# A change to a kernel

A Trainium2 kernel in raw Bass for eight cores. Each change is traced through the code before it is run; then its result is given, and at the end why.

## The inputs

From the reference program:

~~~python
kernel_name = 'mk_cond_seq_d1_seqx_r2_6d04ed'
~~~

The reference program's inputs, by name, type and shape, before any split over the cores:

~~~text
x: float32 [16, 512, 512]
cond_1024: float32 [16, 512]
L0_cond_ln1_w: float32 [512]
L0_cond_ln1_b: float32 [512]
L0_cond_ln2_w: float32 [512]
L0_cond_ln2_b: float32 [512]
L0_cond_wq: float32 [512, 512]
L0_cond_bq: float32 [512]
L0_cond_wk: float32 [512, 512]
L0_cond_bk: float32 [512]
L0_cond_wv: float32 [512, 512]
L0_cond_bv: float32 [512]
L0_cond_wo: float32 [512, 512]
L0_cond_bo: float32 [512]
L0_cond_wt_attn: float32 [512, 1024]
L0_cond_bt_attn: float32 [1024]
L0_cond_wt_ffn: float32 [512, 1024]
L0_cond_bt_ffn: float32 [1024]
L0_cond_w1: float32 [512, 2048]
L0_cond_b1: float32 [2048]
L0_cond_w2: float32 [2048, 512]
L0_cond_b2: float32 [512]
~~~

## The kernel

This version passes the check below. Parts that the changes do not touch are left out, as marked.

~~~python
from contextlib import ExitStack
import concourse.bass as bass
from concourse import mybir
ALU = mybir.AluOpType
ACT = mybir.ActivationFunctionType
AX = mybir.AxisListType
F32 = mybir.dt.float32
F32R = mybir.dt.float32r
P = 128
HI, LO = 0, 1
PASSES = [(HI, HI), (HI, LO), (LO, HI)]
Q_LO, Q_HI, K_HI, K_LO = range(4)
STACK_PARTS = [slice(Q_HI, K_HI + 1), slice(Q_LO, K_HI + 1, 2), slice(Q_HI, K_LO + 1, 2)]
EPS = 1e-5
DMA = 16
VECS = ("ln1_w", "ln1_b", "ln2_w", "ln2_b", "bq", "bk", "bv", "bt_attn", "bt_ffn", "b1")
def r(ap):
    return ap.bitcast(F32R)
def wait(eng, sem, value):
    if value > 0:
        eng.wait_ge(sem, value)
def conditioned_layer(nc, x, condT_in, vecs, wq, wk, wv, wo, bo, wt_attn, wt_ffn, w1, w2, b2, out):
    NB, T, D = x.shape
    KF = w1.shape[0]
    HD = 32
    NH = D // HD
    TT = T // P
    KD = D // P
    HG = P // HD
    NG = NH // HG
    RING = 8
    SUB = 4
    VW = 2 * HD + 1
    HALF = D // 2
    SCALE = float(HD) ** -0.5
# ... lines 36 to 42 left out
    place = [(nc.sbuf_base + 63) // 64 * 64]
    def at(name, shape, offset):
        return nc.alloc_sbuf_tensor_at(name, shape, F32, offset=offset)
    def take(n_bytes):
        offset = place[0]
        place[0] += (n_bytes + 63) // 64 * 64
        assert place[0] <= nc.sbuf_usable_end
        return offset
    def sb(name, shape):
        n = 4
        for s in shape[1:]:
            n *= s
        return at(name, shape, take(n))
    ident = sb("ident", [P, P])
# ... lines 57 to 69 left out
    xnT_place = take(2 * KD * T * 4)
    xnT = at("xnT", [P, 2, KD, T], xnT_place)
    staging = sb("staging", [P, 4, T])
# ... lines 73 to 75 left out
    W_BYTES, FRING, RAW = 2 * KD * D * 4, 5, 4
    AHEAD = 3
# ... lines 78 to 85 left out
    TILE = T * 4
    p_place, pf_place, halves_place, attnT_place = take(8 * TILE), take(4 * TILE), take(4 * TILE), take(8 * TILE)
    p_hi = at("p_hi", [P, 4, T], p_place)
    p_lo = at("p_lo", [P, 4, T], p_place + 4 * TILE)
    p_full = at("p_full", [P, 4, T], pf_place)
    u_place = take(2 * TILE)
    u_sb = at("u_sb", [VW, 2, T], u_place)
    rows = at("rows", [P, 2, T], u_place)
    ROW = 96
    halves = at("halves", [P, 2, 2, T], halves_place)
    third_halves = at("third_halves", [P, 2, T], qkv_place + (FRING - 1) * 2 * D * 4)
    attnT = at("attnT", [P, 2, NG, T], attnT_place)
    wt_raw = [[at(f"wt_raw_attn{h}", [P, KD, D], p_place + h * 4 * TILE) for h in range(2)],
              [at(f"wt_raw_ffn{h}", [P, KD, D], xnT_place + (1 - h) * 4 * TILE) for h in range(2)]]
    w_raw = {"k": at("w_raw_k", [P, 2, KD, HALF], pf_place), "q": at("w_raw_q", [P, 2, KD, HALF], halves_place),
             "v": at("w_raw_v", [P, 2, KD, HALF], xnT_place), "o": at("w_raw_o", [P, 2, KD, HALF], p_place + 4 * TILE)}
    t_rows = [[at(f"t_rows_attn{h}", [NB, D], attnT_place + h * TILE) for h in range(2)], [xt, xt]]
    staging_second = at("staging_second", [P, 4, T], xnT_place + 4 * TILE)
    sums = sb("sums", [HG * 16, T // 16])
    recips = sb("recips", [HG * 16, 3, T // 16])
# ... lines 106 to 108 left out
    stack_place = take(2 * RING * T * 4)
    stack = at("stack", [P, 2, RING, T], stack_place)
    xt_second = at("xt_second", [P, T], stack_place)
    f_mod = at("f_mod", [P, KD, T], stack_place)
# ... lines 113 to 117 left out
    with ExitStack() as whole:
        def sem(name):
            return whole.enter_context(nc.semaphore(name))
        st_pair, s_pair = (whole.enter_context(nc.psum_tensor(f"{name}_pair", [P, 2, 512], F32)) for name in ("st", "s"))
        ps = [pair[:, e, :] for pair in (st_pair, s_pair) for e in range(2)]
        ps += [whole.enter_context(nc.psum_tensor(f"ps{i}", [P, 512], F32)) for i in range(4, 8)]
        ST, S, G, TR, U = ps[0:2], ps[2:4], ps[4:6], ps[6], ps[7]
        ACC, HB, TB = ps[0:4], ps[4:6], ps[6:8]
# ... lines 126 to 130 left out
        t_ready, t_copied, t_turned = sem("t_ready"), sem("t_copied"), sem("t_turned")
# ... lines 132 to 137 left out
        qk_ready, qk_hi, qk_lo = sem("qk_ready"), sem("qk_hi"), sem("qk_lo")
        stack_landed = [sem(f"stack_landed{i}") for i in range(RING)]
# ... lines 140 to 161 left out
        W_PIECES = [("k", 0), ("q", 0), ("v", 0), ("k", 1), ("q", 1), ("v", 1), ("o", 0), ("o", 1)]
        W_FIRST = 2
        W_SPLIT_AT = {36: ("v", 0), 41: ("k", 1), 45: ("q", 1), 46: ("v", 1), 51: ("o", 0), 54: ("o", 1)}
        def whole_slot(t):
            return [SUB * t + s for s in range(SUB)]
        UNITS = [("k", 0, 2, whole_slot(0)), ("q", 0, 2, whole_slot(1)), ("v", 0, 2, whole_slot(2)),
                 ("k", 0, 3, whole_slot(3)), ("q", 0, 3, whole_slot(4)), ("v", 0, 3, whole_slot(5)),
                 ("o", -1, 0, [24, 25, 27]), ("o", -1, 1, [28, 30, 31]), ("o", -1, 2, [33, 34, 36]),
                 ("o", -1, 3, [37, 38, 40]), ("k", 1, 0, whole_slot(9)), ("q", 1, 0, whole_slot(10)),
                 ("v", 1, 0, whole_slot(11)), ("k", 1, 1, whole_slot(12)), ("q", 1, 1, whole_slot(13)),
                 ("v", 1, 1, [55, 57, 59, 60])]
        SPREAD = [[0, 1, 3, 4], [5, 6, 8, 9], [11, 12, 14, 15], [16, 17, 18, 19], [20, 22, 23, 24], [26, 28, 30, 31]]
        FIRST = {("v", 0): [44, 44, 45, 45], ("k", 1): [46] * SUB, ("q", 1): [48, 48, 50, 51], ("v", 1): [52, 53, 54, 55]}
        def unit_slots(b, i):
            kind, _, n, slots = UNITS[i]
            if b == 0 and i < len(SPREAD):
                return SPREAD[i]
            return FIRST.get((kind, n), slots) if b == -1 else slots
        def evacuated_at(b, i):
            kind, rel, n, _ = UNITS[i]
            if b == -1 and n == 1 and kind in "kq":
                return 47 if kind == "k" else 52
            if (kind, rel, n) == ("k", 1, 1):
                return 53
            if (kind, rel, n) == ("k", 0, 3) and b:
                return 18
            return unit_slots(b, i)[-1] + 1
        TURNS = sorted([(36 if t == 8 else SUB * t + 1, "neg", (t + 2) // NH, (t + 2) % NH // 2) for t in range(0, NH, 2)]
# ... lines 190 to 192 left out
        ATTN_AT = [{37: (0, 0), 51: (0, 1)}, {3: (-1, 2), 18: (-1, 3), 47: (0, 0), 54: (0, 1)}]
        RECIP_AT = {23: (0, 0), 39: (0, 1), 55: (0, 2), 7: (-1, 3)}
        STACK_LATE = {45: [(1, 0)], 47: [(1, 1)], 48: [(1, 2)], 49: [(1, 3)], 57: [(1, 4)], 58: [(1, 5)], 60: [(1, 6)]}
        STACK_AT = {-1: {45: [(1, 0)], 47: [(1, 1)], 48: [(1, 2)], 49: [(1, 3)],
                         54: [(1, 4)], 56: [(1, 5)], 60: [(1, 6)], 62: [(1, 7)]},
                    0: STACK_LATE | {12: [(0, 8)], 13: [(0, 9)], 14: [(0, 10)], 16: [(0, 11)],
                                     26: [(0, 12)], 27: [(0, 13)], 29: [(0, 14)], 32: [(0, 15)]},
                    1: {0: [(0, 7)], 10: [(0, 8)], 11: [(0, 9)], 13: [(0, 10)], 16: [(0, 11)],
                        26: [(0, 12)], 27: [(0, 13)], 29: [(0, 14)], 32: [(0, 15)]}}
        WARM_UP = 10
        BIAS_AT = {9: 0, 10: 1}
        STEPS = NB * KF
        FIRST_PIECES = 2 * AHEAD
        FW_LOAD_AT = {40: 0, 41: 1, 42: 2, 43: 3, 53: 4, 60: 5, 61: 6}
        FW_SPLIT_AT = {52: 0, 57: 2, 58: 1, 60: 3, 62: 4}
        FIRST_ORDER = [0, 2, 1, 3, 4, 5]
        UP_AT = {55: (0, [0]), 56: (0, [1]), 57: (0, [2]), 59: (0, [3]),
                 60: (1, [0]), 61: (1, [1]), 62: (1, [2]), 63: (1, [3])}
        F_LAG = 1
        ATTN_STEP, RECIP_STEP, SPREAD_STEP = {1: 2, 3: 3}, 1, 2
        O_STEP = {4 + n: n for n in range(TT)}
        RES_STEP = {5 + n: n for n in range(TT)}
        STATS_STEP = {6 + n: n for n in range(TT)}
        TURN_STEP = {10 + f: f for f in range(KD)}
        DONE_STEP = {KF + 1: 0, STEPS: 1}
        WT_LOAD_AT = {(-1, 50): 1, (0, 5): 0}
        CONDITION_AT = {(-1, 58): (1, 0), (-1, 59): (1, 1), (-1, 61): (1, 2), (-1, 62): (1, 3),
                        (0, 10): (0, 0), (0, 11): (0, 1), (0, 12): (0, 2), (0, 13): (0, 3)}
        T_COPY_AT, T_TURN_AT, MODULATION_AT = {(-1, 63): 1, (0, 14): 0}, {(0, 2): 1, (0, 15): 0}, {(0, 3): "scale", (0, 16): "shift"}
        T_BANKS = [[ps[4], ps[5]], [TR, U]]
        MOD_BANK = [[ps[7][:, 0:KD * NB], ps[6][:, 0:KD * NB]], [TR[:, 0:KD * NB]] * 2]
        POOL_KT = [(), ()]
        ADD_HALVES_AT = {27: (0, 0), 43: (0, 1), 59: (0, 2), 11: (-1, 3)}
        MOMENTS_AT, ROWS_AT = 15, {16: 0, 17: 1, 19: 2, 20: 3}
        RESID_AT = {3: 0, 7: 1, 13: 2, 17: 3}
        MOMENTS2_AT, ROWS2_AT = 44, [47, 47, 48, 48]
        UNMAXED = NH * NB - 4
        def halves_for(bb, g):
            return third_halves if (bb, g) == (NB - 1, 2) else halves[:, g % 2]
        def f_bank(f):
            return TR if f % 2 == 0 else G[1]
        def staging_for(bb, g):
            return staging_second if (bb, g) == (0, 1) else staging
        def s_banks(bb, pair):
            first = bb == 0 and pair < SUB * HG // 2
            return (ST, st_pair) if first and pair % 2 == 0 else (S, s_pair)
        def u_bank(head):
            return S[0] if head >= UNMAXED and head % 2 == 0 else U
        def splits_on_pool(n):
            return n % SUB in POOL_KT[n // 64]
        def pair_split(eng, m):
            wait(eng, split_dve, m + 1)
            wait(eng, split_pool, sum(splits_on_pool(n) for n in range(2 * m + 2)))
        def unit_index(kind, b, n):
            if kind in "qk":
                return 2 * KD * b + 2 * n + (kind == "q")
            return 4 * b + n
        def bank_freed(b, i):
            freed = {"k": qk_lo, "q": qk_lo, "v": v_lo, "o": res_done}
            j, back = i - 2, 0
            while True:
                if j < 0:
                    j, back = j + len(UNITS), back + 1
                kind, rel, n, _ = UNITS[j]
                if b - back < -1:
                    return freed[kind], 0
                if not 0 <= b - back + rel < NB:
                    j -= 2
                    continue
                return freed[kind], unit_index(kind, b - back + rel, n) + 1
# ... lines 263 to 275 left out
        def passes(one_pass):
            for b in range(-1, NB):
                one_pass(b, {rel for rel in (-1, 0, 1) if 0 <= b + rel < NB})
        def lagging(tau, lag):
            u = tau - lag
            return (0 if u >= 0 else -1), (u % 64) // SUB, u % SUB
        def weights_split(eng, n, h):
            i = W_PIECES.index((n, h))
            if i < W_FIRST:
                eng.wait_ge(w_lo_first, i + 1)
            else:
                eng.wait_ge(w_lo_done, i + 1 - W_FIRST)
        def first_order(part):
            early = [(part, j) for j, (a, _) in enumerate(PASSES) if a == HI]
            late = [(k, j) for k in range(KD) for j, (a, _) in enumerate(PASSES) if a == LO]
            return early + late * (part == KD - 1)
        def fw_split(eng, j):
            if j < FIRST_PIECES:
                wait(eng, fw_lo_first, FIRST_ORDER.index(j) + 1)
            else:
                wait(eng, fw_lo, j + 1 - FIRST_PIECES)
        def fw_piece(j):
            i, words = j // 2, raw[:, j % RAW, :]
            if j % 2 == 0:
                return w1_ring[:, i % FRING, HI], w1_ring[:, i % FRING, LO], words.rearrange("p (k n) -> p k n", k=KD)
            return w2_ring[:, i % FRING, HI], w2_ring[:, i % FRING, LO], words
        def w_piece(n, h):
            c = slice(h * HALF, (h + 1) * HALF)
            return w_at[n][:, HI, :, c], w_at[n][:, LO, :, c], w_raw[n][:, h]
        def out_projection(pe, bank, n, part):
            for m in range(4 * part, 4 * part + 4):
                g, j = m // 3, m % 3
                a, c = PASSES[j]
                last = pe.matmul(bank[:], r(attnT[:, a, g, n * P:(n + 1) * P]), r(w_o[:, c, g, :]),
                                 start=(m == 0), stop=(m == 11))
            return last
        def downs(eng, n):
            if n <= 0:
                return
            b, c = divmod(n, KF)
            if c == 0:
                wait(eng, acc_ready, TT * b)
            else:
                wait(eng, down_done, (KF - 1) * b + c)
        with nc.Block() as block:
            @block.tensor
            def _(pe):
                def condition(i, h, k):
                    if k % 2 == 0:
                        pe.wait_ge(wt_landed[i][h][k // 2], DMA)
                    last = pe.matmul(T_BANKS[i][h][0:NB, :], condT[:, k, :], wt_raw[i][h][:, k, :],
                                     start=(k == 0), stop=(k == KD - 1))
                    if k == KD - 1:
                        last.then_inc(t_ready, 1)
                def turn_condition(i, h):
                    pe.wait_ge(t_copied, 2 * i + 2 - h)
                    for k in range(KD):
                        last = pe.transpose(MOD_BANK[i][h][:, k * NB:(k + 1) * NB], t_rows[i][h][0:NB, k * P:(k + 1) * P],
                                            ident[0:NB, 0:NB])
                    last.then_inc(t_turned, 1)
                def project(b, i, part):
                    kind, rel, n, subs = UNITS[i]
                    bank, bb = G[i % 2], b + rel
                    if part == 0:
                        wait(pe, *bank_freed(b, i))
                        if (bb, n) == (0, 0) and kind in "qk":
                            pe.wait_ge(w_hi_done, W_PIECES.index((kind, 0)) + 1)
                        elif bb == 0:
                            for h in ((0, 1) if kind == "o" else (n // 2,)):
                                weights_split(pe, kind, h)
                    if kind in "qk":
                        if kind == "k" and n == 0:
                            wait(pe, xn_lo, KD * bb + part + 1)
                        order = [(k, j) for k, j in first_order(part)] if (bb, n) == (0, 0) else [(part, j) for j in range(3)]
                        for k, j in order:
                            a, c = PASSES[j]
                            if (bb, n, k, a) == (0, 0, 0, LO):
                                weights_split(pe, kind, 0)
                            last = pe.matmul(bank[:], r(w_at[kind][:, a, k, n * P:(n + 1) * P]),
                                             r(lnT[bb][:, c, k, :]), start=(part == 0 and (k, j) == order[0]),
                                             stop=(part == KD - 1 and (k, j) == order[-1]))
                        if part == KD - 1:
                            last.then_inc(qk_ready, 1)
                    elif kind == "v":
                        half, tile = n // 2, 2 * (n % 2) + part // 2
                        o = bank[:, (part // 2) * HALF:(part // 2 + 1) * HALF]
                        for k in (2 * (part % 2), 2 * (part % 2) + 1):
                            for j, (a, c) in enumerate(PASSES):
                                last = pe.matmul(o, r(lnT[bb][:, a, k, tile * P:(tile + 1) * P]),
                                                 r(w_at["v"][:, c, k, half * HALF:(half + 1) * HALF]),
# ... lines 366 to 374 left out
                def attend(b, live, tau):
                    rel, h, kt0 = lagging(tau, 4)
                    for kt in (kt0, kt0 + 1) if rel in live else ():
                        n = 64 * (b + rel) + SUB * h + kt
                        pair_split(pe, n // 2)
                        if n == 0:
                            wait(pe, mod_done, 1)
                            wait(pe, t_copied, 3)
                        if kt == 0:
                            last_heads = NH * (b + rel) + h >= UNMAXED
# ... lines 385 to 391 left out
                        pe.matmul(u_bank(NH * (b + rel) + h)[0:VW, :], r(v_op[:, kt, h, :]), r(p_lo[:, kt, :]),
                                  start=False, stop=(kt == TT - 1)).then_inc(av_done, 1)
                def up(i, parts=range(KD)):
                    b, c = i // KF, i % KF
                    if parts[0] == 0:
# ... lines 397 to 401 left out
                        fw_split(pe, 2 * i)
                    for k in parts:
                        if c == 0:
                            wait(pe, fn_lo, KD * b + k + 1)
                        for j, (a, d) in enumerate(PASSES):
                            last = pe.matmul(HB[i % 2][:], r(w1_ring[:, i % FRING, a, k, :]), r(fnT[b][:, d, k, :]),
                                             start=(k == 0 and j == 0), stop=(k == KD - 1 and j == 2))
                    if parts[-1] == KD - 1:
                        last.then_inc(h_ready, 1)
                def spread_recips(bb, g):
                    wait(pe, recip_row_landed, 2 * DMA * (NG * bb + g + 1))
                    pe.matmul(TR[:], r(head_ones[ROW:ROW + 2 * HG, :]), r(rows[ROW:ROW + 2 * HG, 1, :]),
                              start=True, stop=True).then_inc(recip_spread, 1)
                def one_pass(b, live):
                    if b == 0:
                        pe.wait_ge(ones_done, 2)
                        pe.wait_ge(head_ones_step, 4)
                    for tau in range(64):
                        t, s = tau // SUB, tau % SUB
                        if 0 in live and tau % 2 == 0:
# ... lines 422 to 426 left out
                            for e in range(2):
                                pe.matmul(ST[e][:], r(stack[0:97, 1, t % RING, (s + e) * P:(s + e + 1) * P]),
                                          r(stack[0:97, 0, t % RING, :]), start=True, stop=True).then_inc(st_ready, 1)
                        if tau % 2 == 0:
                            attend(b, live, tau)
                        rel, h = (t + 4) // NH, (t + 4) % NH
                        if rel in live and tau % 2 == 0:
                            pair = (SUB * h + s) // 2
                            wait(pe, max_done, 32 * (b + rel) + pair - (b == -1))
                            if s == 0:
                                wait(pe, stack_landed[h % RING], 3 * DMA * (2 * (b + rel) + h // RING + 1))
                            for e in range(2):
                                pe.matmul(s_banks(b + rel, pair)[0][e][:], r(stack[0:96, 0, h % RING, (s + e) * P:(s + e + 1) * P]),
                                          r(stack[0:96, 1, h % RING, :]), start=True, stop=True).then_inc(s_ready, 1)
                        for i, (_, rel, _, _) in enumerate(UNITS):
                            for part, slot in enumerate(unit_slots(b, i)):
                                if slot == tau and rel in live:
                                    project(b, i, part)
                        for i, (when, kind, rel, n) in enumerate(TURNS):
                            if when != tau or rel not in live or (kind == "x" and b == -1):
                                continue
                            if kind == "neg":
# ... lines 449 to 454 left out
                                pe.transpose(TR[0:2 * TT, 0:P], neg_max[:, n % 2].rearrange("p h q -> p (h q)"),
                                             ident[:]).then_inc(neg_turned, 1)
                            elif kind == "recip":
                                wait(pe, *turn_bank_freed(b, i))
# ... lines 459 to 477 left out
                        if (b, tau) in T_TURN_AT:
                            if T_TURN_AT[b, tau] == 1:
                                pe.wait_ge(neg_copied, 2)
                            turn_condition(1, T_TURN_AT[b, tau])
                        if b == NB - 1 and tau in UP_AT:
                            up(*UP_AT[tau])
                pe.wait_ge(ident_done, 1)
                for _ in range(WARM_UP):
                    pe.matmul(ps[7][:, 0:P], ident[:], ident[:], start=True, stop=True)
                pe.wait_ge(cond_landed, DMA)
                for k in range(KD):
                    condition(0, 1, k)
                pe.wait_ge(z_done, 2)
                for f in range(KD):
                    for q in range(2):
                        pe.transpose(ps[f][:, q * P:(q + 1) * P], xz[:, q, f * P:(f + 1) * P], ident[:])
                for k in range(KD):
                    condition(0, 0, k)
                    if k == 1:
                        turn_condition(0, 1)
                pe.wait_ge(z_done, TT)
                for f in range(KD):
                    for q in range(2, TT):
                        last = pe.transpose(ps[f][:, q * P:(q + 1) * P], xz[:, q, f * P:(f + 1) * P], ident[:])
                    last.then_inc(x_turned, 1)
                    if f == 2:
                        turn_condition(0, 0)
                passes(one_pass)
                def down(i):
                    b, c = i // KF, i % KF
                    wait(pe, hid_lo, i + 1)
                    fw_split(pe, 2 * i + 1)
                    if i == 0:
                        wait(pe, full_done, 32 * NB)
                        wait(pe, max_done, 32 * NB)
                        wait(pe, u_copied, NH * NB - 1)
                    for q in range(TT):
                        if c == 0 and b:
                            wait(pe, acc_read, TT * (b - 1) + q + 1)
                        for j, (a, d) in enumerate(PASSES):
                            last = pe.matmul(ACC[q][:], r(hid[:, 2 * (i % 2) + a, q * P:(q + 1) * P]),
                                             r(w2_ring[:, i % FRING, d, :]), start=(c == 0 and j == 0),
                                             stop=(c == KF - 1 and j == 2))
                        if c == KF - 1:
                            last.then_inc(acc_ready, 1)
                    if c < KF - 1:
                        last.then_inc(down_done, 1)
# ... lines 525 to 555 left out
            def _(act):
                def round_weight(n, h):
                    hi, _, words = w_piece(n, h)
                    act.wait_ge(w_landed[n, h], DMA)
                    act.activation(r(hi), words, ACT.Copy).then_inc(w_hi_done, 1)
                def round_fw(j):
                    hi, _, words = fw_piece(j)
                    act.wait_ge(fw_landed[j % RAW], DMA * (j // RAW + 1))
                    if j % 2 == 0:
                        wait(act, h_ready, j // 2 - FRING + 1)
                    else:
                        downs(act, j // 2 - FRING + 1)
                    if j == 2 * (FRING - 1):
                        wait(act, attn_lo, NG + 3)
                    act.activation(r(hi), words, ACT.Copy).then_inc(fw_hi, 1)
                def copy_condition(i, h):
                    act.wait_ge(t_ready, 2 * i + 2 - h)
                    if i:
                        act.wait_ge(xn_lo, KD)
                        act.wait_ge(t_turned, 3 - h)
                    act.activation(t_rows[i][h][0:NB, :], T_BANKS[i][h][0:NB, :], ACT.Copy).then_inc(t_copied, 1)
                def evacuate(b, i):
                    kind, rel, n, _ = UNITS[i]
                    bank, bb = G[i % 2], b + rel
                    if kind in "qk":
                        wait(act, qk_ready, unit_index(kind, bb, n) + 1)
                        if kind == "k":
                            for j in range(HG):
                                if (bb, n) == (0, 2):
                                    wait(act, stack_landed[j], 3 * DMA)
                                if (bb, n) != (0, 1):
                                    wait(act, stack_landed[(n + 1) % 2 * HG + j], 3 * DMA * (2 * bb + (n + 1) // 2))
                        part, bias = (K_HI, col["bk"]) if kind == "k" else (Q_HI, col["bq"])
                        act.activation(r(staging_for(bb, n)[:, part, :]), bank[:], ACT.Identity,
# ... lines 590 to 596 left out
                def copy_u(bb, h):
                    wait(act, av_done, 64 * bb + SUB * h + 4)
                    wait(act, halves_landed[h % 2], 2 * DMA * (8 * bb + h // 2))
                    wait(act, sum_landed[h % 2], DMA * (8 * bb + h // 2))
                    act.activation(u_sb[:, h % 2, :], u_bank(NH * bb + h)[0:VW, :], ACT.Copy).then_inc(u_copied, 1)
                def attention_hi(bb, g):
                    wait(act, normed, NG * bb + g + 1)
                    wait(act, o_ready, 4 * bb)
                    if bb == 0 and g == 0:
                        act.wait_ge(qk_ready, 2 * KD)
                        act.wait_ge(v_ready, 4)
                    act.activation(r(attnT[:, HI, g, :]), halves_for(bb, g)[:, 0, :], ACT.Identity,
                                   bias=vec[:, col["bv"] + g:col["bv"] + g + 1]).then_inc(attn_hi, 1)
                def modulate_second(b, f, bank):
                    wait(act, f_turned, KD * b + f + 1)
                    wait(act, st_ready, 64 * NB - 16)
                    act.activation(f_mod[:, f, :], bank[:], ACT.Identity, bias=mod[:, 1, 1, f, b:b + 1],
                                   scale=mod[:, 1, 0, f, b:b + 1]).then_inc(ft_copied, 1)
                def one_pass(b, live):
                    if b == 0:
                        act.wait_ge(w_lo_done, len(W_PIECES) - W_FIRST)
                    for tau in range(64):
# ... lines 619 to 646 left out
                        if s == 2:
                            rel, h = (0, t - 1) if t >= 1 else (-1, NH - 1)
                            if rel in live:
                                copy_u(b + rel, h)
                        if (b, tau) in T_COPY_AT:
                            copy_condition(1, T_COPY_AT[b, tau])
                        if b == -1 and tau in W_SPLIT_AT:
                            round_weight(*W_SPLIT_AT[tau])
                        for i, (kind, rel, _, _) in enumerate(UNITS):
                            if evacuated_at(b, i) == tau and rel in live and kind != "o":
                                evacuate(b, i)
                        if b >= 0 and tau in ATTN_AT[b]:
                            rel, g = ATTN_AT[b][tau]
                            attention_hi(b + rel, g)
                def modulate_first(f):
                    act.wait_ge(x_turned, f + 1)
                    act.wait_ge(mod_done, 1)
                    wait(act, xn_lo, f - 1)
                    act.activation((xt, xt_second)[f % 2][:], ps[f][:], ACT.Identity, bias=mod[:, 0, 1, f, 0:1],
                                   scale=mod[:, 0, 0, f, 0:1]).then_inc(xt_copied, 1)
# ... lines 667 to 692 left out
            def _(dve):
                def modulation(i, part):
                    w, b, t = col["ln%d_w" % (i + 1)], col["ln%d_b" % (i + 1)], col[("bt_attn", "bt_ffn")[i]]
                    def over_batch(c):
                        return vec[:, c:c + KD].unsqueeze(2).broadcast_to([P, KD, NB])
# ... lines 698 to 711 left out
                def split_first_weight(n, count):
                    hi, lo, words = w_piece(n, 0)
                    dve.wait_ge(w_hi_done, count)
                    dve.tensor_tensor(r(lo), words, hi, ALU.subtract).then_inc(w_lo_first, 1)
                def split_fw(j):
                    hi, lo, words = fw_piece(j)
                    dve.wait_ge(fw_hi, j + 1 - FIRST_PIECES)
                    dve.tensor_tensor(r(lo), words, hi, ALU.subtract).then_inc(fw_lo, 1)
                def split_first_fw(j):
                    hi, lo, words = fw_piece(j)
                    dve.wait_ge(fw_landed[j % RAW], DMA * (j // RAW + 1))
                    dve.tensor_copy(r(hi), words).then_inc(fw_hi_first, 1)
                    dve.wait_ge(fw_hi_first, FIRST_ORDER.index(j) + 1)
                    dve.tensor_tensor(r(lo), words, hi, ALU.subtract).then_inc(fw_lo_first, 1)
                def split_turned(hi_done, lo_done, to, b, f, tile):
                    dve.tensor_copy(r(to[:, HI, f, :]), tile[:]).then_inc(hi_done, 1)
                    wait(dve, hi_done, KD * b + f + 1)
                    dve.tensor_tensor(r(to[:, LO, f, :]), tile[:], to[:, HI, f, :], ALU.subtract).then_inc(lo_done, 1)
                def residual(bb, n, bank):
                    wait(dve, o_ready, TT * bb + n + 1)
                    wait(dve, resid_ready, TT * bb + n + 1)
                    dve.tensor_tensor(res[bb][:, n, :], bank[:], res[bb][:, n, :], ALU.add).then_inc(res_done, 1)
                def second_stats(bb, n):
                    wait(dve, res_done, TT * bb + n + 1)
                    if n == 0:
                        wait(dve, z_done, TT * NB)
                        wait(dve, fz_done, TT * bb)
                    dve.bn_stats(stats[:, n, :], res[bb][:, n, :]).then_inc(fstats_done, 1)
                def second_moments(bb, n):
                    wait(dve, fstats_done, TT * bb + n + 1)
                    dve.bn_aggr(mean_var[:, n, :], stats[:, n, :]).then_inc(fmv_done, 1)
                def evacuate(b, i):
                    kind, rel, n, _ = UNITS[i]
                    bank, bb = G[i % 2], b + rel
                    if kind in "qk":
# ... lines 747 to 749 left out
                        dve.scalar_tensor_tensor(r(to[:, lo, :]), bank[:], vec[:, bias + n:bias + n + 1],
                                                 to[:, hi, :], ALU.add, ALU.subtract).then_inc(qk_lo, 1)
                    elif kind == "v":
                        wait(dve, v_hi, 4 * bb + n + 1)
                        k, h = 2 * (n % 2), 8 * (n // 2)
                        dve.tensor_tensor(r(v_op[:, k:k + 2, h:h + 8, HD:2 * HD]),
                                          bank[:].rearrange("p (k h e) -> p k h e", k=2, h=8),
                                          v_op[:, k:k + 2, h:h + 8, 0:HD], ALU.subtract).then_inc(v_lo, 1)
                    else:
                        residual(bb, n, bank)
                def split_probabilities(b, live, tau):
                    rel, h, kt = lagging(tau, 2)
                    n = 64 * (b + rel) + SUB * h + kt
                    if rel in live and tau % 2 == 0:
                        mine = slice(kt, kt + 2 - splits_on_pool(n + 1))
                        wait(dve, exp_done, n // 2 + 1)
                        dve.tensor_tensor(r(p_lo[:, mine, :]), p_full[:, mine, :], p_hi[:, mine, :],
                                          ALU.subtract).then_inc(split_dve, 1)
                def reciprocals(bb, g):
                    for i in range(2):
                        wait(dve, sum_landed[i], DMA * (8 * bb + 2 * g + 2))
                    wait(dve, recip_done, NG * bb + g)
                    dve.reciprocal(recips[:, 0, :], sums[:]).then_inc(recip_full, 1)
                def normalise(bb, g):
                    wait(dve, recip_spread, NG * bb + g + 1)
                    wait(dve, halves_added, NG * bb + g + 1)
                    a = halves_for(bb, g)[:, 0, :]
                    dve.tensor_tensor(a, TR[:], a, ALU.mult).then_inc(normed, 1)
                def attention_lo(bb, g):
                    wait(dve, attn_hi, NG * bb + g + 1)
                    dve.scalar_tensor_tensor(r(attnT[:, LO, g, :]), halves_for(bb, g)[:, 0, :],
                                             vec[:, col["bv"] + g:col["bv"] + g + 1], attnT[:, HI, g, :],
                                             ALU.add, ALU.subtract).then_inc(attn_lo, 1)
                def one_pass(b, live):
                    for tau in range(64):
# ... lines 785 to 790 left out
                        if rel in live and tau % 2 == 0:
# ... lines 792 to 795 left out
                            dve.tensor_reduce(neg_max[:, h // 2 % 2, h % 2, s:s + 2], s_banks(bb, (SUB * h + s) // 2)[1][:], AX.X,
                                              ALU.max, negate=True).then_inc(max_done, 1)
                        if 1 in live and b >= 0 and tau in (6, 8, 10, 12):
                            i = (tau - 6) // 2
# ... lines 800 to 837 left out
                        for i, slot in enumerate(ROWS2_AT):
                            if b != NB - 1 or slot != tau:
                                continue
                            if i == 0:
                                dve.wait_ge(frstd_done, 1)
                                for h in range(NH - HG, NH):
                                    wait(dve, stack_landed[h % RING], 3 * DMA * 2 * NB)
                            dve.tensor_scalar(zrows[:, i, :], res[0][:, i, :], neg_mean[:, i:i + 1], rstd[:, i:i + 1],
                                              ALU.add, ALU.mult).then_inc(fz_done, 1)
# ... lines 847 to 911 left out
            def _(pool):
                def moments(bb, sems, nth):
                    mv, moments, rs = sems
                    wait(pool, mv, TT * (bb + 1))
                    pool.tensor_scalar(neg_mean[:], mean_var[:, :, 0], -1.0, 0.0, ALU.mult, ALU.add).then_inc(moments, 1)
                    pool.tensor_scalar(var_eps[:], mean_var[:, :, 1], EPS, 1.0, ALU.add, ALU.mult).then_inc(moments, 1)
                    wait(pool, moments, 2 * nth)
                    pool.tensor_tensor(rstd[:], var_eps[:], minus_half[:], ALU.pow).then_inc(rs, 1)
                    wait(pool, rs, nth)
                FIRST_NORM, SECOND_NORM = (mv_done, moments_done, rstd_done), (fmv_done, fmoments_done, frstd_done)
                def normal_rows(i, rows_in, rows_out, z):
                    pool.tensor_scalar(rows_out[:, i, :], rows_in[:, i, :], neg_mean[:, i:i + 1], rstd[:, i:i + 1],
                                       ALU.add, ALU.mult).then_inc(z, 1)
                def second_rows(bb, i):
                    if i == 0:
                        for h in range(NH - HG, NH):
                            wait(pool, stack_landed[h % RING], 3 * DMA * 2 * NB)
                        wait(pool, f_turned, KD * bb)
                    normal_rows(i, res[bb], zrows, fz_done)
                def residual_bias(bb, i):
                    if i == 0:
                        pool.wait_ge(resid_landed, DMA * (bb + 1))
                        pool.wait_ge(bias_landed, 2 * DMA)
                    pool.tensor_tensor(res[bb][:, i, :], res[bb][:, i, :], bo_b[:], ALU.add).then_inc(resid_ready, 1)
                def add_b2(bb, i):
                    wait(pool, fz_done, TT * bb + i + 1)
                    pool.tensor_tensor(res[bb][:, i, :], res[bb][:, i, :], b2_b[:], ALU.add).then_inc(b2_added, 1)
                def split_probabilities(b, live, tau):
                    rel, h, kt = lagging(tau, 1)
                    n = 64 * (b + rel) + SUB * h + kt
                    if rel in live and splits_on_pool(n):
                        wait(pool, exp_done, n // 2 + 1)
                        pool.tensor_tensor(r(p_lo[:, kt, :]), p_full[:, kt, :], p_hi[:, kt, :],
                                           ALU.subtract).then_inc(split_pool, 1)
                def split_weight(n, h):
                    hi, lo, words = w_piece(n, h)
                    pool.wait_ge(w_hi_done, W_PIECES.index((n, h)) + 1)
                    pool.tensor_tensor(r(lo), words, hi, ALU.subtract).then_inc(w_lo_done, 1)
                def split_recips(bb, g):
                    wait(pool, recip_full, NG * bb + g + 1)
                    wait(pool, recip_row_landed, 2 * DMA * (NG * bb + g))
                    pool.tensor_copy(r(recips[:, 1, :]), recips[:, 0, :]).then_inc(recip_hi, 1)
                    wait(pool, recip_hi, NG * bb + g + 1)
                    pool.tensor_tensor(r(recips[:, 2, :]), recips[:, 0, :], recips[:, 1, :],
                                       ALU.subtract).then_inc(recip_done, 1)
                def add_halves(bb, g):
                    for i in range(2):
                        wait(pool, halves_landed[i], 2 * DMA * (8 * bb + 2 * g + 2))
                    a = halves_for(bb, g)[:, 0, :]
                    pool.tensor_tensor(a, a, halves_for(bb, g)[:, 1, :], ALU.add).then_inc(halves_added, 1)
                pool.memset(ident[:], 0.0).then_inc(ident_zero, 1)
                pool.wait_ge(ident_zero, 1)
                pool.affine_select(out=ident[:], in_=ident[:], compare_op=ALU.not_equal, fill=1.0, base=0,
# ... lines 965 to 972 left out
                pool.wait_ge(half_done, 1)
                pool.memset(stack[96:97, 1, :, :], 1.0).then_inc(ones_done, 1)
                pool.wait_ge(ones_done, 1)
                pool.memset(v_op[:, :, :, 2 * HD:VW], 1.0).then_inc(ones_done, 1)
                pool.wait_ge(ones_done, 2)
                for half in range(2):
# ... lines 979 to 1014 left out
            def _(sp):
                def heads_out(bb, h):
                    j, g = h % HG, h // HG
                    wait(sp, u_copied, NH * bb + h + 1)
                    wait(sp, recip_done, NG * bb + g)
                    sp.dma_start(sums[16 * j:16 * j + 16, :], u_sb[2 * HD:VW, h % 2, :]).then_inc(sum_landed[h % 2], DMA)
                    if j == 0 and (bb, g) == (NB - 1, 2):
                        wait(sp, qk_ready, 2 * KD * NB)
# ... lines 1023 to 1025 left out
                    for c in range(2):
                        sp.dma_start(halves_for(bb, g)[HD * j:HD * (j + 1), c, :],
                                     u_sb[HD * c:HD * (c + 1), h % 2, :]).then_inc(halves_landed[h % 2], DMA)
                def load_condition_pair(i, weight, h, pair):
                    k = 2 * pair
                    sp.dma_start(wt_raw[i][h][:, k:k + 2], weight[h, :, k:k + 2]).then_inc(wt_landed[i][h][pair], DMA)
                def load_condition(i, weight, h):
                    for pair in range(2):
                        load_condition_pair(i, weight, h, pair)
                def load_weight(n, h):
                    sp.dma_start(w_raw[n][:, h], W_IN[n][h]).then_inc(w_landed[n, h], DMA)
                def recip_rows(bb, g):
                    wait(sp, recip_done, NG * bb + g + 1)
                    wait(sp, recip_spread, NG * bb + g)
                    for part in range(2):
                        sp.dma_start(rows[ROW + HG * part:ROW + HG * (part + 1), 1, :],
                                     recips[:, 1 + part, :]).then_inc(recip_row_landed, DMA)
                def load_fw(j):
                    i, c = j // 2, j // 2 % KF
                    if j >= RAW:
                        fw_split(sp, j - RAW)
                    words = raw[:, j % RAW, :]
                    if j % 2 == 0:
                        sp.dma_start(words.rearrange("p (k n) -> p k n", k=KD), w1[c]).then_inc(fw_landed[j % RAW], DMA)
                    else:
                        sp.dma_start(words, w2[c * P:(c + 1) * P, :]).then_inc(fw_landed[j % RAW], DMA)
                def store(b):
                    for q in range(TT):
                        wait(sp, acc_read, TT * b + q + 1)
                        sp.dma_start(out_v[b, :, q, :], res[b][:, q, :]).then_inc(out_stored, DMA)
                def one_pass(b, live):
                    for tau in range(64):
# ... lines 1058 to 1064 left out
                        for when, kind, rel, n in TURNS:
                            if kind == "neg" and when + 2 == tau and rel in live:
                                bb = b + rel
                                wait(sp, neg_copied, 8 * bb + n + 1)
                                h = 2 * n % RING
                                sp.dma_start(stack[96:97, 0, h:h + 2, :].rearrange("a h t -> a (h t)"), rows[ROW:ROW + 2 * TT, 0, n % 2 * P:(n % 2 + 1) * P]
                                             ).then_inc(neg_landed[n % 2], DMA)
                        for rel, h in STACK_AT[b].get(tau, ()):
                            if rel not in live:
                                continue
                            bb, g, j = b + rel, h // HG, h % HG
                            wait(sp, qk_lo, 2 * KD * bb + 2 * g + 2)
                            wait(sp, st_ready, 64 * bb + SUB * (h - RING) + 4)
                            for i, parts in enumerate(STACK_PARTS):
                                sp.dma_start(stack[HD * i:HD * (i + 1), :, h % RING, :],
                                             staging_for(bb, g)[HD * j:HD * (j + 1), parts, :]).then_inc(stack_landed[h % RING], DMA)
                        if (b, tau) in WT_LOAD_AT:
                            if WT_LOAD_AT[b, tau]:
                                weights_split(sp, "v", 1)
                            else:
                                for h in range(HG, 2 * HG):
                                    wait(sp, stack_landed[h], 3 * DMA)
                            load_condition(1, wt_ffn, WT_LOAD_AT[b, tau])
                        if b == 0 and tau in BIAS_AT:
                            to, bias = ((bo_b, bo), (b2_b, b2))[BIAS_AT[tau]]
                            sp.dma_start(to[:], bias.rearrange("(a d) -> a d", a=1).partition_broadcast(P)).then_inc(bias_landed, DMA)
# ... lines 1091 to 1096 left out
                        if b == NB - 1 and tau in FW_LOAD_AT:
                            if FW_LOAD_AT[tau] == 0:
                                wait(sp, qk_ready, 2 * KD * NB)
                                wait(sp, v_ready, 4 * NB)
                            load_fw(FW_LOAD_AT[tau])
                sp.dma_start(condT[:], condT_in).then_inc(cond_landed, DMA)
                for i in range(2):
                    load_condition_pair(0, wt_attn, 1, i)
                    sp.dma_start(xz[:, 2 * i:2 * i + 2, :], x_v[0, :, 2 * i:2 * i + 2, :]).then_inc(x0_landed[i], DMA)
                W_IN = {"k": wk, "q": wq, "v": wv, "o": wo}
                sp.dma_start(vec[:], vecs).then_inc(vec_landed, DMA)
                load_condition(0, wt_attn, 0)
                for n, h in W_PIECES:
                    if n == "o" and h == 0:
                        sp.wait_ge(t_ready, 1)
                    load_weight(n, h)
# ... lines 1113 to 1130 left out
CORES = 8
def build_program(shapes):
    nc = bass.Bass("TRN2", target_bir_lowering=False)
    args = [nc.dram_tensor(name, shape, F32, kind="ExternalInput").ap() for name, shape in shapes.items()]
    args.append(nc.dram_tensor("layer_out", shapes["x_part"], F32, kind="ExternalOutput").ap())
    conditioned_layer(nc, *args)
    return nc
def kernel(**inputs):
# ... lines 1139 to 1142 left out
    D = x.shape[2]
    n = x.shape[0] // CORES
    def halves_of(w):
        return np.ascontiguousarray(w.reshape(D // P, P, 2, w.shape[1] // 2).transpose(2, 1, 0, 3))
# ... lines 1147 to 1155 left out
    for core in range(CORES):
# ... lines 1157 to 1164 left out
~~~

## The check

Each version is built for the chip and then run in the instruction-level simulator with its race detector on. The run must end, and the outputs must be finite and agree with the reference within bounds. A version can fail by a data race, a semaphore race, a deadlock, NaN or inf, wrong values, a read of memory that it has not written, or a refusal by the build. The simulator fills memory that was never written with NaN and refuses most reads of bytes that still belong to an earlier tile.

## Change 1, to the kernel above

~~~diff
--- before.py
+++ after.py
@@ -96,7 +96,7 @@
     third_halves = at("third_halves", [P, 2, T], qkv_place + (FRING - 1) * 2 * D * 4)
     attnT = at("attnT", [P, 2, NG, T], attnT_place)
     wt_raw = [[at(f"wt_raw_attn{h}", [P, KD, D], p_place + h * 4 * TILE) for h in range(2)],
-              [at(f"wt_raw_ffn{h}", [P, KD, D], xnT_place + (1 - h) * 4 * TILE) for h in range(2)]]
+              [at(f"wt_raw_ffn{h}", [P, KD, D], (xnT_place + 4 * TILE, p_place)[h]) for h in range(2)]]
     w_raw = {"k": at("w_raw_k", [P, 2, KD, HALF], pf_place), "q": at("w_raw_q", [P, 2, KD, HALF], halves_place),
              "v": at("w_raw_v", [P, 2, KD, HALF], xnT_place), "o": at("w_raw_o", [P, 2, KD, HALF], p_place + 4 * TILE)}
     t_rows = [[at(f"t_rows_attn{h}", [NB, D], attnT_place + h * TILE) for h in range(2)], [xt, xt]]
@@ -170,7 +170,7 @@
                  ("o", -1, 3, [37, 38, 40]), ("k", 1, 0, whole_slot(9)), ("q", 1, 0, whole_slot(10)),
                  ("v", 1, 0, whole_slot(11)), ("k", 1, 1, whole_slot(12)), ("q", 1, 1, whole_slot(13)),
                  ("v", 1, 1, [55, 57, 59, 60])]
-        SPREAD = [[0, 1, 3, 4], [5, 6, 8, 9], [11, 12, 14, 15], [16, 17, 18, 19], [20, 22, 23, 24], [26, 28, 30, 31]]
+        SPREAD = [[0, 1, 3, 4], [5, 6, 8, 9], [14, 15, 16, 17], [17, 18, 19, 20], [21, 22, 23, 24], [26, 28, 30, 31]]
         FIRST = {("v", 0): [44, 44, 45, 45], ("k", 1): [46] * SUB, ("q", 1): [48, 48, 50, 51], ("v", 1): [52, 53, 54, 55]}
         def unit_slots(b, i):
             kind, _, n, slots = UNITS[i]
@@ -196,10 +196,11 @@
         STACK_AT = {-1: {45: [(1, 0)], 47: [(1, 1)], 48: [(1, 2)], 49: [(1, 3)],
                          54: [(1, 4)], 56: [(1, 5)], 60: [(1, 6)], 62: [(1, 7)]},
                     0: STACK_LATE | {12: [(0, 8)], 13: [(0, 9)], 14: [(0, 10)], 16: [(0, 11)],
-                                     26: [(0, 12)], 27: [(0, 13)], 29: [(0, 14)], 32: [(0, 15)]},
+                                     27: [(0, 12)], 28: [(0, 13)], 30: [(0, 14)], 32: [(0, 15)]},
                     1: {0: [(0, 7)], 10: [(0, 8)], 11: [(0, 9)], 13: [(0, 10)], 16: [(0, 11)],
                         26: [(0, 12)], 27: [(0, 13)], 29: [(0, 14)], 32: [(0, 15)]}}
         WARM_UP = 10
+        KEEP_WARM = (6, 8)
         BIAS_AT = {9: 0, 10: 1}
         STEPS = NB * KF
         FIRST_PIECES = 2 * AHEAD
@@ -216,6 +217,7 @@
         TURN_STEP = {10 + f: f for f in range(KD)}
         DONE_STEP = {KF + 1: 0, STEPS: 1}
         WT_LOAD_AT = {(-1, 50): 1, (0, 5): 0}
+        ACT_STACKS = {(0, 2), (0, 3)}
         CONDITION_AT = {(-1, 58): (1, 0), (-1, 59): (1, 1), (-1, 61): (1, 2), (-1, 62): (1, 3),
                         (0, 10): (0, 0), (0, 11): (0, 1), (0, 12): (0, 2), (0, 13): (0, 3)}
         T_COPY_AT, T_TURN_AT, MODULATION_AT = {(-1, 63): 1, (0, 14): 0}, {(0, 2): 1, (0, 15): 0}, {(0, 3): "scale", (0, 16): "shift"}
@@ -338,7 +340,7 @@
                     bank, bb = G[i % 2], b + rel
                     if part == 0:
                         wait(pe, *bank_freed(b, i))
-                        if (bb, n) == (0, 0) and kind in "qk":
+                        if (kind, bb, n) == ("q", 0, 0):
                             pe.wait_ge(w_hi_done, W_PIECES.index((kind, 0)) + 1)
                         elif bb == 0:
                             for h in ((0, 1) if kind == "o" else (n // 2,)):
@@ -346,10 +348,11 @@
                     if kind in "qk":
                         if kind == "k" and n == 0:
                             wait(pe, xn_lo, KD * bb + part + 1)
-                        order = [(k, j) for k, j in first_order(part)] if (bb, n) == (0, 0) else [(part, j) for j in range(3)]
+                        held_back = (kind, bb, n) == ("q", 0, 0)
+                        order = first_order(part) if held_back else [(part, j) for j in range(3)]
                         for k, j in order:
                             a, c = PASSES[j]
-                            if (bb, n, k, a) == (0, 0, 0, LO):
+                            if held_back and (k, a) == (0, LO):
                                 weights_split(pe, kind, 0)
                             last = pe.matmul(bank[:], r(w_at[kind][:, a, k, n * P:(n + 1) * P]),
                                              r(lnT[bb][:, c, k, :]), start=(part == 0 and (k, j) == order[0]),
@@ -408,6 +411,11 @@
                                              start=(k == 0 and j == 0), stop=(k == KD - 1 and j == 2))
                     if parts[-1] == KD - 1:
                         last.then_inc(h_ready, 1)
+                def stay_warm(i):
+                    if i == 1:
+                        pe.wait_ge(t_copied, 2)
+                    for _ in range(KEEP_WARM[i]):
+                        pe.matmul(ps[5][:, 0:P], ident[:], ident[:], start=True, stop=True)
                 def spread_recips(bb, g):
                     wait(pe, recip_row_landed, 2 * DMA * (NG * bb + g + 1))
                     pe.matmul(TR[:], r(head_ones[ROW:ROW + 2 * HG, :]), r(rows[ROW:ROW + 2 * HG, 1, :]),
@@ -485,23 +493,28 @@
                 for _ in range(WARM_UP):
                     pe.matmul(ps[7][:, 0:P], ident[:], ident[:], start=True, stop=True)
                 pe.wait_ge(cond_landed, DMA)
-                for k in range(KD):
-                    condition(0, 1, k)
+                condition(0, 1, 0)
+                condition(0, 1, 1)
                 pe.wait_ge(z_done, 2)
                 for f in range(KD):
                     for q in range(2):
                         pe.transpose(ps[f][:, q * P:(q + 1) * P], xz[:, q, f * P:(f + 1) * P], ident[:])
-                for k in range(KD):
-                    condition(0, 0, k)
-                    if k == 1:
-                        turn_condition(0, 1)
+                condition(0, 1, 2)
+                condition(0, 1, 3)
+                stay_warm(0)
+                condition(0, 0, 0)
+                condition(0, 0, 1)
+                turn_condition(0, 1)
+                condition(0, 0, 2)
+                condition(0, 0, 3)
                 pe.wait_ge(z_done, TT)
                 for f in range(KD):
                     for q in range(2, TT):
                         last = pe.transpose(ps[f][:, q * P:(q + 1) * P], xz[:, q, f * P:(f + 1) * P], ident[:])
                     last.then_inc(x_turned, 1)
-                    if f == 2:
+                    if f == 1:
                         turn_condition(0, 0)
+                stay_warm(1)
                 passes(one_pass)
                 def down(i):
                     b, c = i // KF, i % KF
@@ -650,6 +663,12 @@
                                 copy_u(b + rel, h)
                         if (b, tau) in T_COPY_AT:
                             copy_condition(1, T_COPY_AT[b, tau])
+                        if b == -1 and tau == 46:
+                            act.wait_ge(qk_lo, 2)
+                            for bb, h in sorted(ACT_STACKS):
+                                for i, parts in enumerate(STACK_PARTS):
+                                    act.dma_start(stack[HD * i:HD * (i + 1), :, h, :],
+                                                  staging[HD * h:HD * (h + 1), parts, :]).then_inc(stack_landed[h], DMA)
                         if b == -1 and tau in W_SPLIT_AT:
                             round_weight(*W_SPLIT_AT[tau])
                         for i, (kind, rel, _, _) in enumerate(UNITS):
@@ -1070,7 +1089,7 @@
                                 sp.dma_start(stack[96:97, 0, h:h + 2, :].rearrange("a h t -> a (h t)"), rows[ROW:ROW + 2 * TT, 0, n % 2 * P:(n % 2 + 1) * P]
                                              ).then_inc(neg_landed[n % 2], DMA)
                         for rel, h in STACK_AT[b].get(tau, ()):
-                            if rel not in live:
+                            if rel not in live or (b + rel, h) in ACT_STACKS:
                                 continue
                             bb, g, j = b + rel, h // HG, h % HG
                             wait(sp, qk_lo, 2 * KD * bb + 2 * g + 2)
@@ -1079,9 +1098,7 @@
                                 sp.dma_start(stack[HD * i:HD * (i + 1), :, h % RING, :],
                                              staging_for(bb, g)[HD * j:HD * (j + 1), parts, :]).then_inc(stack_landed[h % RING], DMA)
                         if (b, tau) in WT_LOAD_AT:
-                            if WT_LOAD_AT[b, tau]:
-                                weights_split(sp, "v", 1)
-                            else:
+                            if WT_LOAD_AT[b, tau] == 0:
                                 for h in range(HG, 2 * HG):
                                     wait(sp, stack_landed[h], 3 * DMA)
                             load_condition(1, wt_ffn, WT_LOAD_AT[b, tau])
@@ -1100,9 +1117,10 @@
                                 wait(sp, v_ready, 4 * NB)
                             load_fw(FW_LOAD_AT[tau])
                 sp.dma_start(condT[:], condT_in).then_inc(cond_landed, DMA)
+                load_condition_pair(0, wt_attn, 1, 0)
                 for i in range(2):
-                    load_condition_pair(0, wt_attn, 1, i)
                     sp.dma_start(xz[:, 2 * i:2 * i + 2, :], x_v[0, :, 2 * i:2 * i + 2, :]).then_inc(x0_landed[i], DMA)
+                load_condition_pair(0, wt_attn, 1, 1)
                 W_IN = {"k": wk, "q": wq, "v": wv, "o": wo}
                 sp.dma_start(vec[:], vecs).then_inc(vec_landed, DMA)
                 load_condition(0, wt_attn, 0)
~~~

### Trace

1. The diff, hunk by hunk.
- `wt_raw_ffn1` moves from `xnT_place` to `p_place`; `wt_raw_ffn0` stays at `xnT_place + 4 * TILE`.
- `SPREAD` entries 2, 3 and 4 shift (v(0,2), k(0,3), q(0,3); banks G[0], G[1], G[0]).
- Stack loads of heads 12, 13 and 14 in pass 0 go to tau 27, 28 and 30.
- New `KEEP_WARM` and `ACT_STACKS`.
- `project`: k(0,0) now waits for its split weights and runs in plain order; only q(0,0) keeps `first_order`.
- New `stay_warm`, writing `ps[5][:, 0:P]`.
- The PE prelude is reordered, with two `stay_warm` calls.
- ACT issues six stack DMAs at (-1, 46); SP skips heads 2 and 3.
- `weights_split(sp, "v", 1)` is dropped before the ffn condition load.
- The SP prelude moves the second condition pair behind both x loads.

2. Can the ffn1 load at (-1, 50) overwrite live bytes at `p_place`? `[P, KD, D]` is 4*512*4 = 8192 bytes, the size of 4*TILE, so it covers `p_hi` and `wt_raw_attn0` and stops before `w_raw_o`. The attn0 readers are `condition(0, 0, k)` on PE. SP's stack load of head 0 at tau 45 waits `qk_lo` >= 2. That needs k(0,0) and q(0,0), which PE issues after those condition matmuls; matmuls complete in order. The old bytes are dead by then.

3. Is the new tile read before `p_hi` is produced in pass 0? PE reads it at (-1, 58), 59, 61 and 62. ACT's `copy_condition(1, 1)` at (-1, 63) waits `t_ready` >= 3, after the last of these. The exponentials of pass 0 lie in lines left out; anything ACT writes later is ordered by this wait.

4. Does the dropped wait on v's second piece expose `w_raw_v` at `xnT_place`? The load no longer writes there. ACT waits `w_lo_done` >= 6 at the start of pass 0, and DVE's probability splits follow ACT through `exp_done`. The removed wait protected only the old address as far as the printed lines show.

5. `SPREAD`. v(0,2) runs at 14 to 17 and is evacuated at 18. k(0,3) begins at 17 in G[1], after waiting `qk_lo` >= 6 for q(0,2). It is evacuated at 21. q(0,3) begins at 21 in G[0], waiting `v_lo` >= 3, and is evacuated at 25. v(0,3) then waits `qk_lo` >= 7. Attention with lag 4 needs head 8 at tau 36, after both v evacuations (18 and 32).

6. Stack loads. Head 12 at tau 27 waits `qk_lo` >= 8 and `st_ready` >= 20, head 4's scores at tau 16 to 18. Its first S matmul is at tau 32. Head 14 at 30 waits `st_ready` >= 28, which PE reaches at 26. No cycle forms.

7. `project`. For k(0,0), `weights_split` waits `w_lo_first` >= 1; `split_first_weight` waits `w_hi_done` first, so the high words are covered transitively. Previously the same wait stood before k's last matmuls, and k publishes `qk_ready` only at its end, so moving it earlier takes nothing from DVE. The x parts still wait `xn_lo` part by part. q still waits `w_hi_done` >= 2, then `w_lo_first` >= 2 at `held_back and (k, a) == (0, LO)`. Start and stop remain one each.

8. ACT stacks. At (-1, 46) ACT waits `qk_lo` >= 2; it evacuates q(0,0) at tau 44, so it does not wait on its own later work. Sources are staging partitions 64:96 and 96:128. Each of `stack_landed[2]` and `[3]` gets 48. SP's load of head 10 waits `st_ready` >= 12, which PE can reach only after waiting `stack_landed[2]` >= 48. The two engines' increments are therefore ordered. Staging reuse by k(0,2) also waits for 48 on slots 0 to 3.

9. Prelude, accumulation. `condition(0, 1, 0)` and `condition(0, 1, 1)` open a group in `T_BANKS[0][1]`, which is `ps[5]`. The transposes in between write `ps[0]` to `ps[3]`. By the Trainium skill's PSUM page, `first_mm` clears bits only in its own bank, so the group resumes correctly with parts 2 and 3. The moved condition pair is awaited at k = 2 through `wt_landed[0][1][1]`.

10. Who still needs `ps[5]` when `stay_warm(0)` runs? The new order is `condition(0, 1, 3)`, then `stay_warm(0)`. With k = 3 the first publishes `last.then_inc(t_ready, 1)`, value 1. On ACT, `copy_condition(0, 1)` waits `t_ready` >= 2*0 + 2 - 1 = 1, then reads `T_BANKS[i][h][0:NB, :]`, the whole row of `ps[5]`. Its call is in lines left out, but `turn_condition(0, 1)` waits `t_copied` >= 1 for that copy.

11. `stay_warm(0)` does `for _ in range(KEEP_WARM[i])`, six trips of `pe.matmul(ps[5][:, 0:P], ident[:], ident[:], start=True, stop=True)`. Its only wait, `pe.wait_ge(t_copied, 2)`, is under `if i == 1`. The `t_copied` >= 1 wait comes later, in `turn_condition(0, 1)`, after `condition(0, 0, 0)` and `condition(0, 0, 1)`. So the six writes to partitions 0:128, columns 0:128 have no order against ACT's read of partitions 0:NB in the same bank, columns 0:128 included. If the write wins, those condition values become identity rows.

12. Does any other edge close it? PE runs straight from the `t_ready` increment into the warm matmuls, and ACT is released by that same increment. ACT cannot have copied earlier, as the sum is incomplete before it. The Trainium skill's PSUM page says that a TensorE write and a ScalarE read in one bank and quadrant at the same time is a collision, even at disjoint columns. No edge exists.

13. `stay_warm(1)`. It waits `t_copied` >= 2, so both condition copies are done before `ps[5]` is overwritten. Its next user is G[1] under q(0,0), on the same engine with `start=True`. The turn of (0,0) after f == 1 uses `ps[7]`, where the warm-up writes were earlier on PE. This second call is ordered; the first is not.

14. Weighing. The moved ffn1 tile, the later units and the ACT stack loads are closed by their waits. The fault met first is in the prelude: `stay_warm(0)` writes `ps[5]` while ACT's copy of the first condition result is unordered with it, on every schedule. Overwritten values could follow, but the race detector should report the unordered pair of accesses first. The forecast is a data race on PSUM bank `ps[5]`.

Verdict before the run: it fails with a data race (chance of passing: 4 in 100).

### Result

The version failed with a data race.

~~~text
PsumBankConflict: PSUM bank conflict (core 0): Activation READ(ps5) and the earlier PE WRITE(ps5) both use PSUM bank 5, partitions 0-31, and nothing orders them: the earlier instruction is PE instruction #28 and engine Activation is only synchronized with PE instructions through #22.
Prior Instruction I-131 :  PE Matmult out=[dt.float32@ps5_set:[[512, 128], [1, 128]]] in=[dt.float32@ident_43_set:[[128, 128], [1, 128]], dt.float32@ident_43_set:[[128, 128], [1, 128]]] start_tensor_calc=True stop_tensor_calc=True tile_size=(128, 128) tile_position=(0, 0) 
Current Instruction I-2653 : ACT Activation out=[dt.float32@t_rows_attn1_85_set:[[512, 2], [1, 512]]] in=[dt.float32@ps5_set:[[512, 2], [1, 512]], 0, 1, 0] func=ActivationFunctionType.Copy  update:S[t_copied]++1
~~~

## Trying a fix

Steps 10 to 12 found it. Ten warm-up, four condition matmuls and eight transposes make PE's #1 to #22; `stay_warm(0)` is #23 to #28. Activation's `t_ready` wait covers PE instructions through #22 and no later ones, so its `t_rows_attn1` copy of `ps5` is unordered with #28. The first filler needs another, unread bank.

~~~diff
--- before.py
+++ after.py
@@ -416,5 +416,5 @@
                         pe.wait_ge(t_copied, 2)
                     for _ in range(KEEP_WARM[i]):
-                        pe.matmul(ps[5][:, 0:P], ident[:], ident[:], start=True, stop=True)
+                        pe.matmul((ps[7], ps[5])[i][:, 0:P], ident[:], ident[:], start=True, stop=True)
                 def spread_recips(bb, g):
                     wait(pe, recip_row_landed, 2 * DMA * (NG * bb + g + 1))
~~~

At `stay_warm(0)`, `ps[7]` has held only PE warm-up output; `turn_condition(0, 0)` fills it later on PE, before its reader is released. `ps[0]` to `ps[3]` hold transposes, and `ps[4]` and `ps[6]` stay free for their groups. The second call keeps `ps[5]`, behind `t_copied` >= 2, since `ps[7]` then holds modulation data. Counts and space are unchanged. The remaining risk is a later fault in the moved tile, units or ACT stack loads, which this early stop hid. Chance of passing: 87 in 100.

The patched version passed the check.

The run confirms that nothing else in the change fails the check, though no hunk was tested alone; the patched version was not run on a chip. The patch cures the fault: the six first-call matmuls stay, go to `ps[7]`, and need no new wait. Another bank was not the only way: in `ps[5]`, a PE wait for `t_copied` >= 1 before the first call would also order the two accesses. The forecast's words on when the reader of `ps[7]` is released rest on left-out lines. Nothing printed is given up, and no other place needs mending.

## Why change 1 failed

The deciding rule is in the message and on the Trainium skill's PSUM page: a TensorE write and a ScalarE read in one bank and quadrant must be ordered. In the printed code before the change, PE's next writes to `ps[5]` after the condition group came in the projections, behind the `t_copied` waits of `turn_condition`. A chip is exposed to a collision error, wrong read data, or condition values overwritten before the copy. Not run on a chip.

The trace in hindsight. Steps 10 to 12 decided it, and they hold. Steps 3 and 4 rested partly on left-out lines, the exponentials and the call sites, and step 10 named the left-out call of `copy_condition(0, 1)`; the message shows that copy. The pass of the patched version, which keeps the rest of the change, settles for the simulator the doubts over the moved `wt_raw_ffn1`, the dropped `weights_split`, the new `SPREAD`, the ACT stack loads and `stay_warm(1)`. It settles nothing about the chip.

To carry over. When filler matmuls are added to keep the PE warm, list for each call who still reads the chosen PSUM bank or needs its contents. Either find what orders each such reader before the call, or choose a bank that has none. A wait placed under a condition on the call index protects that call and what the engine issues after it, not the calls before it.
